# A change to a kernel

A Trainium2 kernel in raw Bass for eight cores. Each change is traced through the code before it is run; then its result is given, and at the end why.

## The inputs

From the reference program:

~~~python
kernel_name = 'mk_seq_preln_d1_jaxref_1024_9df861'
~~~

The reference program's inputs, by name, type and shape, before any split over the cores:

~~~text
L0_attn_x: float32 [4, 4096, 1024]
L0_attn_W_qkv: float32 [3072, 1024]
L0_attn_conv_w: float32 [3072, 1, 4]
L0_attn_W_z: float32 [1024, 1024]
L0_attn_W_b: float32 [16, 1024]
L0_attn_W_a: float32 [16, 1024]
L0_attn_dt_bias: float32 [16]
L0_attn_A_log: float32 [16]
L0_attn_W_out: float32 [1024, 1024]
L0_ffn_G1_R: float32 [1, 32, 4, 32]
L0_ffn_G2_R: float32 [4, 16, 1, 16]
L0_ffn_G1_I: float32 [1, 32, 4, 32]
L0_ffn_G2_I: float32 [4, 16, 1, 16]
L0_ffn_bias_real: float32 [512]
L0_ffn_bias_imag: float32 [512]
~~~

## The kernel

This version passes the check below. Parts that the changes do not touch are left out, as marked.

~~~python
import numpy as np
import contextlib
import concourse.bass as bass
import concourse.mybir as mybir
F32 = mybir.dt.float32
BF16 = mybir.dt.bfloat16
AF = mybir.ActivationFunctionType
ALU = mybir.AluOpType
H, HD, D, CDIM = 16, 64, 1024, 3072
TT = 512
SPLIT = 5
MASKNEG = -57344.0
NW, NB, NK, NR = 6, 6, 3, 4
def host_prep(inputs):
    f = lambda k: np.asarray(inputs[k], np.float32)
# ... lines 16 to 20 left out
    wall = np.concatenate([W_qkv, W_z], 0)
    wcat = np.ascontiguousarray(
        wall.reshape(32, 128, 8, 128).transpose(0, 3, 2, 1).reshape(32, 128, 1024))
    wout = np.ascontiguousarray(
        W_out.T.reshape(8, 128, 1024).transpose(1, 0, 2).reshape(128, 8192))
    wab = np.ascontiguousarray(
        np.concatenate([W_a, W_b], 0).reshape(32, 8, 128).transpose(2, 1, 0).reshape(128, 256))
    cw = np.ascontiguousarray(
        conv_w[:, 0, :].reshape(24, 128, 4).transpose(1, 0, 2).reshape(128, 96))
    p = np.arange(128)
    r = p % 32
    isa = (r < 16).astype(np.float32)
    hh = r % 16
    prow = np.zeros((128, 2), np.float32)
    prow[:, 0] = np.where(isa > 0, dtb[hh], 0.0)
    prow[:, 1] = np.where(isa > 0, alog[hh], 0.0)
    sel = np.zeros((128, 128), np.float32)
    mask32 = np.zeros((128, 32), np.float32)
    for q in range(128):
        if r[q] < 16:
# ... lines 41 to 46 stand in the diff
            bones32[par * 64:(par + 1) * 64, cc, 2 * cc + par] = 1.0
    bones = np.kron(np.eye(2, dtype=np.float32), np.ones((64, 64), np.float32))
    stc = np.zeros((73, 512), np.float32)
    stc[0:3] = 1.0
    stc[9:] = np.tile(np.repeat(np.eye(64, dtype=np.float32), 2, axis=1), (1, 4))
    mvc = np.zeros((73, 2, 512), np.float32)
    mvc[3:6, 0] = -1.0
    mvc[6:9, 1] = -1.0
    mvc[9:] = np.tile(np.where(np.arange(128)[None, :] < 2 * np.arange(64)[:, None],
                               np.float32(MASKNEG), np.float32(0.0)), (1, 4))[:, None, :]
    def g1cols(R, I):
        out = np.zeros((2, 4, 8, 2, 4, 2, 32), np.float32)
        for k, G in enumerate((R, I)):
            g = np.transpose(G[0], (1, 2, 0)).reshape(4, 4, 8, 32).transpose(0, 2, 1, 3)
            for h in range(2):
                out[k, :, :, h, :, h ^ k, :] = g
        return out.reshape(64, 512)
    def g2rows(R, I):
        return np.concatenate([np.repeat(np.transpose(G[:, :, 0, :], (0, 1, 2)).reshape(4, 256), 8, axis=0)
# ... lines 66 to 72 stand in the diff
        stc=stc, mvc=mvc.reshape(73, 1024),
        biasri=np.concatenate([br, bi]).reshape(1, 1024),
        g1=g1cols(f("L0_ffn_G1_R"), f("L0_ffn_G1_I")),
        g2=g2rows(f("L0_ffn_G2_R"), f("L0_ffn_G2_I")),
        gsel=np.tile(np.eye(8, dtype=np.float32), (8, 1)),
    )
    common = {k: np.ascontiguousarray(v, dtype=np.float32) for k, v in common.items()}
    in_maps = []
    for core in range(8):
        b, half = core // 2, core % 2
        m = dict(common)
        m["x"] = np.ascontiguousarray(x[b])
        m["half"] = np.array([[half]], np.int32)
# ... lines 86 to 88 left out
class Plan:
    def __init__(self, npre, nown):
# ... lines 91 to 93 left out
        for u in range(self.nt):
            self.uses += [(u, K_ + i) for i in range(8)]
            for i in range(8):
                self.uses += [(u, V_ + i), (u, Q_ + i), (u, Z_ + i)] if self.own(u) else [(u, V_ + i)]
# ... lines 98 to 130 left out
        self.bank = {}
    def own(self, u):
        return self.npre <= u < self.nt
    def o(self, u):
        return u - self.npre
# ... lines 136 to 147 left out
def build_program():
    nc = bass.Bass("TRN2", target_bir_lowering=False)
    es = contextlib.ExitStack()
    def din(name, shape):
        return nc.dram_tensor(name, list(shape), F32, kind="ExternalInput").ap()
    def dint(name, shape, dt):
        return nc.dram_tensor(name, list(shape), dt, kind="Internal").ap()
    d_x = din("x", [8 * TT, D])
    d_half = nc.dram_tensor("half", [1, 1], mybir.dt.int32, kind="ExternalInput").ap()
    d_w = din("wcat", [32, 128, 1024])
    d_wout = din("woutd", [128, 8192])
    d_wab = din("wab", [128, 256])
    d_cw = din("cw", [128, 96])
# ... lines 161 to 166 stand in the diff
    d_i128 = din("i128", [128, 128])
    d_stc = din("stc", [73, 512])
    d_mvc = din("mvc", [73, 1024])
    d_bias = din("biasri", [1, 1024])
    d_g1 = din("g1", [64, 512])
    d_g2 = din("g2", [64, 256])
    d_gsel = din("gsel", [64, 8])
    y = nc.dram_tensor("y", [SPLIT * TT, D], F32, kind="ExternalOutput").ap()
    wscr = dint("wscr", [32, 128, 1024], BF16)
    ascr = dint("ascr", [SPLIT, 2, 4, 32, 3, 128], BF16)
    escr = dint("escr", [SPLIT, 16, 4, 128], BF16)
    sb = lambda name, shape, dt=BF16: es.enter_context(nc.sbuf_tensor(name, shape, dt))[:]
# ... lines 179 to 201 left out
    S_f = sb("s_S", [128, 8, 64], F32)
    S_0 = sb("s_S0", [128, 8, 64])
    Sx = [sb(f"s_Sx{i}", [128, 3, 64], F32) for i in range(2)]
    Sb = [sb(f"s_Sb{i}", [128, 3, 64]) for i in range(2)]
# ... lines 206 to 211 left out
    gA = sb("s_gA", [128, 256], F32)
    gEK = gx[:, 0:128]
    gEA = sb("s_gEA", [128, 128])
    a3 = [sb(f"s_a3{i}", [128, 3, 128]) for i in range(2)]
    tmpA = sb("s_tmpA", [128, 128], F32)
    ekT = [sb(f"s_ekT{i}", [128, 64], F32) for i in range(2)]
    gam = [sb(f"s_gam{i}", [128, 32], F32) for i in range(2)]
    gcol = sb("s_gcol", [128, 1], F32)
    rhs32 = sb("s_rhs32", [128, 32], F32)
    bnA = sb("s_bnA", [128, 2, 16], F32)
    bnB = sb("s_bnB", [128, 4, 16], F32)
    wab = sb("s_wab", [128, 8, 32])
# ... lines 224 to 229 stand in the diff
    bones32 = sb("s_bones32", [128, 8, 32])
    i128f = sb("s_i128f", [128, 128], F32)
    i128b = sb("s_i128b", [128, 128])
    biasb = sb("s_biasb", [128, 1024])
    cst = sb("s_cst", [128, 4], F32)
    fg1, fg2, fsel = rr[0:64, 0:512], rr[0:64, 512:768], rr[0:64, 768:776]
    fl = [x2[2 + i][0:64, :].rearrange("p (e d g) -> p e d g", e=8, d=8) for i in range(2)]
    pRG = es.enter_context(nc.psum_tensor("pRG", [128, 2048], F32))[:]
    pR = [pRG[:, 512 * i:512 * i + 512] for i in range(4)]
    pG = es.enter_context(nc.psum_tensor("pG", [128, 512], F32))[:]
    pA = es.enter_context(nc.psum_tensor("pA", [128, 1024], F32))[:]
    pO = es.enter_context(nc.psum_tensor("pO", [128, 512], F32))[:]
    sems = {}
    def sem(name):
        if name not in sems:
            sems[name] = es.enter_context(nc.semaphore(name))
        return sems[name]
# ... lines 247 to 255 left out
    def tensor_program(p):
        pe = nc.tensor
        NPRE, NOWN, NT = p.npre, p.nown, p.nt
# ... lines 259 to 273 left out
        def first_turn(m):
# ... lines 275 to 278 left out
            for dc in range(8):
                ins = pe.transpose(out=pb[:, chunk(dc)], in_=lnx[m % 2][:, chunk(dc)], identity=i128b)
            ins.then_inc(sem("pe_first"), 1)
        def proj(u, cc):
            i = p.wpos[(u, cc)]
            pe.wait_ge(sem(p.wload[i][0]), p.wload[i][1])
            if p.own_halo(u, cc):
# ... lines 286 to 288 left out
                for dc in range(8):
                    ins = pe.matmul(ps[:, 0:4], wr[i % NW][:, chunk(dc)], lhalo[:, dc, :],
                                    start=(dc == 0), stop=(dc == 7))
                ins.then_inc(sem("pe_ownhalo"), 1)
# ... lines 293 to 296 left out
            for dc in range(8):
                ins = pe.matmul(ps, wr[i % NW][:, chunk(dc)], lnxT[u % 2][:, dc, :],
                                start=(dc == 0), stop=(dc == 7))
            ins.then_inc(sem("pe_proj"), 1)
        def conv(u, cc):
# ... lines 302 to 306 left out
            if i < 8 or u <= NPRE:
                pe.wait_ge(sem("v_diag"), p.diags.index(cc) + 1)
            ps = ring(("conv", u, cc), "a_silu", i + 1)
            for tap in range(4):
                ins = pe.matmul(ps, dg[:, cc, chunk(tap)], pre[:, i % NB, tap:tap + 512],
                                start=(tap == 0), stop=(tap == 3))
            ins.then_inc(sem("pe_conv"), 1)
        def ksum(u, j):
# ... lines 315 to 320 left out
            for c in range(4):
                ins = pe.matmul(pG[32 * c:32 * c + 32, 256:384], bones32[:, j, :],
                                ksq[k % NK][:, chunk(c)], start=(j == 0), stop=(j == 7),
                                tile_position=(0, 32 * c))
            ins.then_inc(sem("pe_ksum"), 1)
        def gates_ab(u):
# ... lines 327 to 331 left out
            else:
                pe.wait_ge(sem("v_gam"), u)
            for ab in range(2):
                for dc in range(8):
                    for c in range(4):
                        ins = pe.matmul(pG[32 * c:32 * c + 16, 128 * ab:128 * ab + 128],
                                        wab[:, dc, 16 * ab:16 * ab + 16], lnxT[u % 2][:, dc, chunk(c)],
                                        start=(dc == 0), stop=(dc == 7), tile_position=(0, 32 * c))
            ins.then_inc(sem("pe_gab"), 1)
        def gates_turn(u):
            pe.wait_ge(sem("a_ek"), u + 1)
            pe.wait_ge(sem("v_rhs"), u + 1)
# ... lines 344 to 346 left out
            pe.transpose(out=pG[:, 384:512], in_=gEK, identity=i128f)
            pe.matmul(pG[:, 0:32], sel, rhs32, start=True, stop=True).then_inc(sem("pe_gturn"), 1)
        def decay(u, i):
# ... lines 350 to 354 left out
            for c in range(4):
                ins = pe.matmul(pA[:, c * 256:(c + 1) * 256], st[k % 2][:, chunk(c)], m4[:, c],
                                start=(c % 2 == 0), stop=(c % 2 == 1))
            ins.then_inc(sem("pe_decay"), 1)
        def qk(u, i):
            k = 8 * p.o(u) + i
            pe.wait_ge(sem("a_silu"), p.silu(u, Q_ + i))
            both("v_p", k + 1)
            for c in range(4):
                for par in range(2):
                    rows = slice(par * 64, par * 64 + 64)
                    ins = pe.matmul(pA[:, par * 512 + c * 128:par * 512 + (c + 1) * 128],
# ... lines 367 to 384 stand in the diff
            ins.then_inc(sem("pe_state"), 1)
        def attend(u, i):
            k, a = 8 * p.o(u) + i, 8 * u + i
            pe.wait_ge(sem("v_p"), k + 1)
# ... lines 389 to 395 stand in the diff
                              vt[a % NR][:, c, par * 64:par * 64 + 64],
                              dsb[k % 2][:, par * 512 + c * 128:par * 512 + (c + 1) * 128],
                              start=(c == 0), stop=False, tile_position=(0, par * 64))
            for c in range(4):
                for par in range(2):
                    rows = slice(par * 64, par * 64 + 64)
                    s_in = S_0[rows, i, :] if c == 0 else Sb[k % 2][rows, c - 1, :]
                    ins = pe.matmul(pO[rows, chunk(c)], s_in, eb[rows, i, chunk(c)],
                                    start=False, stop=(c == 3),
                                    tile_position=(par * 64, par * 64))
            ins.then_inc(sem("pe_attend"), 1)
        def sums(u, k):
# ... lines 408 to 414 left out
            for e in range(2):
                pe.matmul(pA[:, e * 512:(e + 1) * 512], bones, osq[e], start=True, stop=False)
                ins = pe.matmul(pA[:, e * 512:(e + 1) * 512], bonesq, qsq[:, e, :],
                                start=False, stop=True)
            ins.then_inc(sem("pe_ss"), 1)
        def out_part(u, c, hf, ps, a, b):
            for cc in range(a, b):
                if c == 0 and hf == 0 and cc % 2 == 0:
                    pe.wait_ge(sem("v_gated"), 4 * p.o(u) + cc // 2 + 1)
                ins = pe.matmul(ps, og[:, cc, chunk(c)], wout[:, cc, hf * 512:(hf + 1) * 512],
                                start=(cc == 0), stop=(cc == 7))
            if b == 8:
                ins.then_inc(sem("pe_out"), 1)
# ... lines 428 to 440 left out
        def ffn(u, c):
# ... lines 442 to 446 left out
            for hf in range(2):
                ps = ring(("ffn", u, c, hf), "v_y", 2 * n + hf + 1)
                for dk in range(8):
                    ins = pe.matmul(ps, ln2T[n % 2][:, dk, :], wbig[:, dk, hf * 512:(hf + 1) * 512],
                                    start=(dk == 0), stop=(dk == 7))
                ins.then_inc(sem("pe_ffn"), 1)
        for m in range(4):
            first_turn(m)
        for u in range(NT):
            late = u - 1 if p.own(u - 1) else None
# ... lines 457 to 470 left out
            elif u > 0:
                state(u - 1, 5)
            conv(u, K_)
            proj(u, K_ + 2)
            if u == 0:
                unfold(4)
                unfold(5)
            conv(u, K_ + 1)
            if late is not None:
                qk(late, 6)
            elif u > 0:
                state(u - 1, 6)
            proj(u, K_ + 3)
            if u == 0:
                unfold(6)
                unfold(7)
            conv(u, K_ + 2)
            ksum(u, 0)
            if late is not None:
                state(late, 6)
                qk(late, 7)
            elif u > 0:
                state(u - 1, 7)
            proj(u, K_ + 4)
            if u == 0:
                unfold(8)
                unfold(9)
            conv(u, K_ + 3)
            ksum(u, 1)
# ... lines 500 to 518 left out
            if u == 0:
                unfold(14)
                unfold(15)
            conv(u, K_ + 6)
            ksum(u, 4)
            conv(u, K_ + 7)
            ksum(u, 5)
            if late is not None:
                sums(late, 3)
            if not p.own(u):
                proj(u, V_)
# ... lines 530 to 535 stand in the diff
                gates_turn(u)
                for i in range(3, 8):
                    proj(u, V_ + i)
                    conv(u, V_ + i - 1)
                    state(u, i - 3)
                conv(u, V_ + 7)
                continue
            for k in range(4):
                a, b = 2 * k, 2 * k + 1
                if k >= 2:
                    sums(u, k - 2)
# ... lines 547 to 588 left out
        u = NT - 1
# ... lines 590 to 612 left out
    def scalar_program(p):
        act = nc.scalar
        NPRE, NOWN, NT = p.npre, p.nown, p.nt
        def rstd(bn, done, val):
            act.activation(out=bn[:, :, 14:15], in_=bn[:, :, 13:14], func=AF.Ln,
                           bias=EPS5).then_inc(sem(done), 1)
            act.wait_ge(sem(done), val + 1)
            act.activation(out=bn[:, :, 15:16], in_=bn[:, :, 14:15], func=AF.Exp,
                           scale=-0.5).then_inc(sem(done), 1)
        def ln1_rstd(m):
            if m >= 4 * NT:
# ... lines 624 to 638 left out
        def first_copy(m):
            act.wait_ge(sem("pe_first"), m + 1)
            act.copy(out=lnxT[0][:, :, chunk(m)],
                     in_=pR[p.bank[("first", m)]].bitcast(BF16).rearrange("p (a b) -> p a b", a=8)
                     ).then_inc(sem("a_first"), 1)
        def pre_copy(u, cc):
# ... lines 645 to 651 left out
            act.copy(out=pre[:, i % NB, 3:515], in_=pR[p.bank[(u, cc)]]).then_inc(sem("a_pre"), 1)
        def silu_k(u, j):
            i, k = p.dpos[(u, K_ + j)], 8 * u + j
            act.wait_ge(sem("pe_conv"), i + 1)
            if u > 0:
                act.wait_ge(sem(f"kturn{(k - 8) % NR}"), 16 * ((k - 8) // NR + 1))
                if p.own(u - 1):
# ... lines 659 to 682 left out
        def silu_z(u, j):
            k = 8 * p.o(u) + j
            act.wait_ge(sem("pe_proj"), p.wpos[(u, Z_ + j)] + 1)
            if k >= NR:
                act.wait_ge(sem("v_og"), k - NR + 1)
            act.activation(out=zp[k % NR], in_=pR[p.bank[(u, Z_ + j)]],
                           func=AF.Silu).then_inc(sem("a_z"), 1)
        def unfold(e):
            act.wait_ge(sem("pe_unfold"), e + 1)
            act.copy(out=wbig.rearrange("p r (f e) -> p e r f", e=16)[:, e],
                     in_=pR[p.bank[("unfold", e)]].rearrange("p (r f) -> p r f", r=8)
                     ).then_inc(sem("a_unfold"), 1)
        def gates_ab(u):
            act.wait_ge(sem("pe_gab"), u + 1)
            if u == 0:
                act.wait_ge(sem("c_prow"), 16)
            else:
                act.wait_ge(sem("pe_gturn"), u)
            act.activation(out=gx[:, 0:128], in_=pG[:, 0:128], func=AF.Exp, bias=prow[:, 0:1])
            act.activation(out=gx[:, 128:256], in_=pG[:, 128:256], func=AF.Exp,
                           scale=-1.0).then_inc(sem("a_gab"), 1)
            act.wait_ge(sem("a_gab"), u + 1)
            act.activation(out=gx, in_=gx, func=AF.Ln, bias=ONE).then_inc(sem("a_gln"), 1)
        def gates_last(u):
# ... lines 707 to 713 stand in the diff
                        act.wait_ge(sem(f"ekeep{c}"), 16 * p.o(u))
                act.activation(out=gEA, in_=gA[:, 0:128], func=AF.Exp).then_inc(sem("a_ea"), 1)
        def gates_k(u):
            act.wait_ge(sem("pe_ksum"), 8 * u + 8)
            act.wait_ge(sem("v_cum"), u + 1)
            act.activation(out=gx[:, 0:128], in_=pG[:, 256:384], func=AF.Ln,
# ... lines 720 to 726 stand in the diff
            if k >= 2:
                act.wait_ge(sem("pe_attend"), k - 1)
            act.activation(out=dsb[k % 2].rearrange("p (r c t) -> p c r t", r=2, c=4),
                           in_=pA.rearrange("p (c r t) -> p c r t", c=4, r=2),
                           func=AF.Exp).then_inc(sem("a_dexp"), 1)
        def square(u, i):
            k = 8 * p.o(u) + i
            act.wait_ge(sem("pe_attend"), k + 1)
            if k >= 2:
                act.wait_ge(sem("pe_ss"), k // 2)
            act.activation(out=osq[k % 2], in_=pO, func=AF.Square).then_inc(sem("a_osq"), 1)
# ... lines 738 to 744 left out
        def norms(u, k):
# ... lines 746 to 751 left out
            act.activation(out=rr, in_=pA, func=AF.Ln, scale=1.0 / 64,
                           bias=EPS11).then_inc(sem("a_r"), 1)
            act.wait_ge(sem("a_r"), 2 * g + 1)
            act.activation(out=rr, in_=rr, func=AF.Exp, scale=-0.5).then_inc(sem("a_r"), 1)
# ... lines 756 to 762 left out
        first_copy(2)
        first_copy(3)
        act.wait_ge(sem("c_prow"), 16)
        act.activation(out=prow[:, 3:4], in_=prow[:, 1:2], func=AF.Exp).then_inc(sem("a_coef"), 1)
        for u in range(NT):
            late = u - 1 if p.own(u - 1) else None
            m = 4 * (u + 1)
            gates_ab(u)
            if late is not None:
                norms(late, 2)
# ... lines 773 to 779 stand in the diff
            if u == 0:
                unfold(3)
            silu_k(u, 0)
            if u == 0:
                unfold(5)
            silu_k(u, 1)
            pre_copy(u, K_ + 3)
            if u == 0:
                unfold(7)
            silu_k(u, 2)
# ... lines 790 to 800 left out
            silu_k(u, 5)
            if late is not None:
                square(late, 7)
            pre_copy(u, K_ + 7)
            if u == 0:
                unfold(15)
            silu_k(u, 6)
            silu_k(u, 7)
            if late is not None:
                norms(late, 3)
# ... lines 811 to 816 stand in the diff
                pre_copy(u, V_ + 3)
                silu_v(u, 2)
                silu_v(u, 3)
                pre_copy(u, V_ + 5)
                silu_v(u, 4)
                ln1_rstd(m + 2)
                silu_v(u, 5)
                pre_copy(u, V_ + 7)
                silu_v(u, 6)
                silu_v(u, 7)
# ... lines 827 to 855 left out
        u = NT - 1
# ... lines 857 to 865 left out
    def vector_program(p):
        dve = nc.vector
        NPRE, NOWN, NT = p.npre, p.nown, p.nt
        built = [0]
        def ln1_stats(m):
            if m >= 4 * NT:
# ... lines 872 to 880 left out
        def ln1_norm(m):
            if m >= 4 * NT:
# ... lines 883 to 887 left out
            dve.tensor_scalar(out=lnx[m % 2], in0=xbuf(m), scalar1=bn[:, 12:13],
                              scalar2=bn[:, 15:16], op0=ALU.subtract,
                              op1=ALU.mult).then_inc(sem("v_norm"), 1)
        def diag(n):
            while built[0] < min(n, len(p.diags)):
# ... lines 893 to 896 left out
                dve.tensor_tensor(out=dg[:, cc, :].rearrange("p (a b) -> p a b", a=4),
                                  in0=i128f[:, None, :].broadcast_to([128, 4, 128]),
                                  in1=cw[:, cc, :, None].broadcast_to([128, 4, 128]),
                                  op=ALU.mult).then_inc(sem("v_diag"), 1)
# ... lines 901 to 947 left out
        def factors():
# ... lines 949 to 951 left out
            dve.tensor_scalar(out=g4, in0=g4, scalar1=-1.0, scalar2=None,
                              op0=ALU.mult).then_inc(sem("v_factor"), 1)
            for i in range(2):
                dve.tensor_tensor(
                    out=fl[i],
                    in0=fg2[:, i * 128:(i + 1) * 128].rearrange("p (e g) -> p e g", e=8)[:, :, None, :]
                    .broadcast_to([64, 8, 8, 16]),
                    in1=fsel[:, None, :, None].broadcast_to([64, 8, 8, 16]),
                    op=ALU.mult).then_inc(sem("v_factor"), 1)
# ... lines 961 to 964 left out
                            ).then_inc(sem("v_unfold"), 1)
        def split3(src, dst, done, val):
            dve.tensor_copy(out=dst[:, 0, :], in_=src).then_inc(sem(done), 1)
            dve.wait_ge(sem(done), val + 1)
            dve.tensor_tensor(out=tmpA, in0=src, in1=dst[:, 0, :],
                              op=ALU.subtract).then_inc(sem(done), 1)
            dve.wait_ge(sem(done), val + 2)
            dve.tensor_copy(out=dst[:, 1, :], in_=tmpA).then_inc(sem(done), 1)
            dve.wait_ge(sem(done), val + 3)
            dve.tensor_tensor(out=tmpA, in0=tmpA, in1=dst[:, 1, :],
# ... lines 975 to 980 stand in the diff
                dve.wait_ge(sem("v_coef"), 1)
            dve.tensor_scalar(out=gx[:, 0:128], in0=gx[:, 0:128], scalar1=prow[:, 2:3],
                              scalar2=None, op0=ALU.mult).then_inc(sem("v_g"), 1)
            dve.wait_ge(sem("v_g"), u + 1)
            if u > 0:
                dve.wait_ge(sem("a_ek"), u)
                dve.wait_ge(sem("v_at"), u)
# ... lines 988 to 1000 stand in the diff
                if o > 0:
                    dve.wait_ge(sem("akeep"), 16 * o)
                    dve.wait_ge(sem("v_tsplit"), 5 * o)
                split3(gA[:, 0:128], a3[0], "v_asplit", 5 * o)
        def gates_k(u):
            dve.wait_ge(sem("a_gk"), u + 1)
            dve.wait_ge(sem("v_cum"), u + 1)
            dve.scalar_tensor_tensor(out=gx[:, 0:128], in0=gx[:, 0:128], scalar=0.5, op0=ALU.mult,
                                     in1=gx[:, 128:256], op1=ALU.add).then_inc(sem("v_lnk"), 1)
            dve.wait_ge(sem("v_lnk"), u + 1)
            if p.o(u) > 0:
                dve.wait_ge(sem("v_tsplit"), 5 * p.o(u))
            dve.tensor_tensor(out=gA[:, 128:256], in0=gA[:, 0:128], in1=gx[:, 0:128],
                              op=ALU.add).then_inc(sem("v_at"), 1)
            if p.own(u):
                o = p.o(u)
                dve.wait_ge(sem("v_at"), u + 1)
                dve.wait_ge(sem("v_asplit"), 5 * o + 5)
                if o > 0:
                    dve.wait_ge(sem("tkeep"), 16 * o)
                split3(gA[:, 128:256], a3[1], "v_tsplit", 5 * o)
# ... lines 1022 to 1028 stand in the diff
        def kscale(u, i):
            a = 8 * u + i
            dve.wait_ge(sem(f"kturn{a % NR}"), 16 * (a // NR + 1))
            dve.wait_ge(sem("v_gam"), u + 1)
            k4 = kt[a % NR].rearrange("p c (r d) -> p c r d", r=2)
            e3 = ekT[u % 2].rearrange("p (c h) -> p c h", c=4)[:, :, 2 * i:2 * i + 2, None]
            dve.tensor_tensor(out=k4, in0=k4, in1=e3.broadcast_to([128, 4, 2, 64]),
                              op=ALU.mult).then_inc(sem("v_kt"), 1)
        def qtil(u, k):
            g = 4 * p.o(u) + k
            dve.wait_ge(sem("a_silu"), p.silu(u, Q_ + 2 * k + 1))
            for par in range(2):
                dve.wait_ge(sem(f"eb{par}{k // 2}"), 16 * (p.o(u) + 1))
            s = 2 * g % NR
            dve.tensor_tensor(out=eb[:, 2 * k:2 * k + 2, :], in0=qp[:, s:s + 2, :],
                              in1=eb[:, 2 * k:2 * k + 2, :], op=ALU.mult).then_inc(sem("v_qt"), 1)
        def scores(u, i):
            k = 8 * p.o(u) + i
            dve.wait_ge(sem("pe_qk"), k + 1)
            dve.wait_ge(sem("g_select"), k + 1)
# ... lines 1049 to 1077 stand in the diff
            dve.wait_ge(sem("a_z"), k + 1)
            if p.o(u) > 0:
                dve.wait_ge(sem("pe_out"), 8 * p.o(u))
                dve.wait_ge(sem("v_gated"), 4 * p.o(u) - 4 + i // 2 + 1)
            dve.tensor_tensor(out=og[:, i, :], in0=pO, in1=zp[k % NR],
                              op=ALU.mult).then_inc(sem("v_og"), 1)
        def gate_norm(u, k):
            g = 4 * p.o(u) + k
            dve.wait_ge(sem("a_r"), 2 * g + 2)
            dve.wait_ge(sem("v_og"), 2 * g + 2)
            o2 = og[:, 2 * k:2 * k + 2, :]
            dve.tensor_tensor(out=o2, in0=o2, in1=rr.rearrange("p (a b) -> p a b", a=2),
                              op=ALU.mult).then_inc(sem("v_gated"), 1)
        def add_out(u, c):
# ... lines 1092 to 1096 left out
            for hf in range(2):
                half = x2[c][:, hf * 512:(hf + 1) * 512]
                dve.wait_ge(sem("pe_out"), 2 * n + hf + 1)
                dve.tensor_tensor(out=half, in0=pR[p.bank[("out", u, c, hf)]], in1=half,
                                  op=ALU.add).then_inc(sem("v_x2"), 1)
                dve.wait_ge(sem("v_x2"), 2 * n + hf + 1)
                ins = dve.bn_stats(out=bn[:, 6 * hf:6 * hf + 6], in_=half)
            ins.then_inc(sem("v_stat2"), 1)
            dve.wait_ge(sem("v_stat2"), 2 * n + 1)
            dve.bn_aggr(out=bn[:, 12:14], in_=bn[:, 0:12]).then_inc(sem("v_stat2"), 1)
        def ln2_norm(u, c, alone=False):
# ... lines 1108 to 1112 left out
            dve.tensor_scalar(out=ln2[n % 2], in0=x2[c], scalar1=bn[:, 12:13],
                              scalar2=bn[:, 15:16], op0=ALU.subtract,
                              op1=ALU.mult).then_inc(sem("v_norm2"), 1)
        def add_bias(u, c):
# ... lines 1117 to 1120 left out
            dve.tensor_tensor(out=x2[c], in0=x2[c], in1=biasb, op=ALU.add).then_inc(sem("v_bias"), 1)
        def add_ffn(u, c):
            n = 4 * p.o(u) + c
            dve.wait_ge(sem("v_bias"), n + 1)
            for hf in range(2):
                half = x2[c][:, hf * 512:(hf + 1) * 512]
                dve.wait_ge(sem("pe_ffn"), 2 * n + hf + 1)
                dve.tensor_tensor(out=half, in0=pR[p.bank[("ffn", u, c, hf)]], in1=half,
                                  op=ALU.add).then_inc(sem("v_y"), 1)
        for val, col in ((1e-5, 0), (1.0, 1), (1e-6, 2), (6.4e-11, 3)):
            dve.memset(cst[:, col:col + 1], val)
        dve.memset(pG, 0.0)
        dve.memset(S_f, 0.0)
        dve.memset(S_0, 0.0)
# ... lines 1135 to 1146 left out
        dve.wait_ge(sem("a_coef"), 1)
        dve.tensor_scalar(out=prow[:, 2:3], in0=prow[:, 3:4], scalar1=-1.0, scalar2=None,
                          op0=ALU.mult).then_inc(sem("v_coef"), 1)
        for u in range(NT):
            late = u - 1 if p.own(u - 1) else None
            m = 4 * (u + 1)
            def kpair(j):
                pre_copy(u, K_ + j)
                diag(j + 4)
            halo_in(u, K_)
            kpair(0)
# ... lines 1158 to 1166 stand in the diff
                kscale(late, 7)
                qtil(late, 3)
            halo_in(u, K_ + 2)
            kpair(2)
            if u == 0:
                unfold(2)
                unfold(4)
# ... lines 1174 to 1187 stand in the diff
                unfold(8)
            halo_out(u, K_ + 2)
            if late is not None:
                gate_z(late, 6)
            halo_in(u, K_ + 6)
            if late is not None:
                chain(late, 7)
            kpair(6)
            if u == 0:
                unfold(10)
# ... lines 1198 to 1200 left out
            if late is not None:
                gate_z(late, 7)
            diag(10)
            ln1_stats(m)
            ln1_stats(m + 1)
            halo_out(u, K_ + 6)
            if not p.own(u):
                halo_in(u, V_)
                pre_copy(u, V_)
                ln1_norm(m)
# ... lines 1211 to 1216 stand in the diff
                diag(14)
                gates_out(u)
                kscale(u, 0)
                kscale(u, 1)
# ... lines 1221 to 1244 stand in the diff
                a, b = 2 * k, 2 * k + 1
                halo_in(u, V_ + a)
                pre_copy(u, V_ + a)
                own_halo(u, Q_ + a)
                diag(16 + 2 * k + 2 if NPRE else 8 + 4 * k + 5)
                if k == 0:
                    gates_k(u)
                    if late is not None:
                        gate_norm(late, 3)
                if k >= 2:
                    gate_norm(u, k - 2)
# ... lines 1256 to 1275 left out
                diag(16 + 2 * k + 3 if NPRE else 8 + 4 * k + 6)
                if k > 0:
                    chain(u, a - 2)
# ... lines 1279 to 1288 left out
                if k > 0:
                    chain(u, b - 2)
# ... lines 1291 to 1301 left out
        u = NT - 1
# ... lines 1303 to 1307 left out
        chain(u, 6)
        scores(u, 7)
        gate_z(u, 6)
        chain(u, 7)
# ... lines 1312 to 1329 left out
    def gpsimd_program(p):
        pool = nc.gpsimd
        NPRE, NOWN, NT = p.npre, p.nown, p.nt
        def const(name, out, in_):
            pool.dma_start(out=out, in_=in_).then_inc(sem(name), 16)
# ... lines 1335 to 1353 left out
        def eb_load(u, h):
# ... lines 1355 to 1357 left out
            if o > 0:
                pool.wait_ge(sem("pe_attend"), 8 * o - 4 + 4 * h)
            for par in range(2):
                src = escr[o].rearrange("h c t -> h (c t)")[8 * h + par:8 * h + 8:2, :]
                pool.dma_start(out=eb[par * 64:(par + 1) * 64, 4 * h:4 * h + 4, :],
                               in_=src[None, :, :].broadcast_to([64, 4, TT])
                               ).then_inc(sem(f"eb{par}{h}"), 16)
# ... lines 1365 to 1369 left out
        def exponents(u, i):
# ... lines 1371 to 1377 left out
            for par in range(2):
                pool.dma_start(out=mv[k % 2][0:3, par * 512:(par + 1) * 512]
                               .rearrange("s (c t) -> s c t", c=4),
                               in_=ascr[o, 0][:, 2 * i + par].rearrange("c s t -> s c t")
                               ).then_inc(sem(f"mv{k % 2}"), 16)
            pool.wait_ge(sem("tkeep"), 16 * (o + 1))
            pool.dma_start(out=st[k % 2][3:9, :].rearrange("q (c t) -> q c t", c=4),
                           in_=ascr[o, 1][:, 2 * i:2 * i + 2].rearrange("c h s t -> (h s) c t")
                           ).then_inc(sem(f"st{k % 2}"), 16)
        def select(u, i):
            k = 8 * p.o(u) + i
            d3 = dsb[k % 2].rearrange("p (a b) -> p a b", a=8)
            pool.wait_ge(sem("a_dexp"), k + 1)
            pool.affine_select(out=d3, in_=d3, pattern=[[0, 8], [1, 128]], compare_op=ALU.is_ge,
# ... lines 1392 to 1404 stand in the diff
        zero_reg = pool.to_reg(0.0)
        pool.wait_ge(sem("v_init"), 1)
        pool.wait_ge(sem("x2"), 16)
        for i in range(1, NW):
            w_load(-1, i)
        const("c_bones", bones, d_bones)
        const("c_bonesq", bonesq, d_bonesq)
        for u in range(NT):
            late = u - 1 if p.own(u - 1) else None
            w_load(u, K_)
            if u == 0:
                for e in range(2):
                    const(f"c_st{e}", st[e], d_stc)
                    const(f"c_mv{e}", mv[e], d_mvc)
            if u == NPRE and NPRE:
                m = 4 * u - 1
                pool.wait_ge(sem(p.turned(m)[0]), p.turned(m)[1])
                pool.tensor_copy(out=lhalo, in_=lnxT[(u - 1) % 2][:, :, 508:512]
                                 ).then_inc(sem("g_lhalo"), 1)
            if late is not None:
                select(late, 6)
                select(late, 7)
            if p.own(u):
# ... lines 1428 to 1440 stand in the diff
            if late is not None:
                state_copy(late, 6)
            w_load(u, K_ + 6)
            w_load(u, K_ + 7)
            if late is not None:
                state_copy(late, 7)
            if p.own(u):
                eb_load(u, 1)
            if u == max(NPRE - 1, 0):
                const("c_bias", biasb, d_bias.broadcast_to([128, 1024]))
# ... lines 1451 to 1458 stand in the diff
            for k in range(4):
                a, b = 2 * k, 2 * k + 1
                w_load(u, V_ + a)
                if k == 0:
                    t_keep(u)
                if k > 0:
                    select(u, a - 2)
                w_load(u, Q_ + a)
                if k > 0:
                    select(u, b - 2)
# ... lines 1469 to 1473 left out
                if k > 0:
                    state_copy(u, a - 2)
                w_load(u, Z_ + b)
                if k > 0:
                    state_copy(u, b - 2)
            if u == 0 and NPRE == 0:
                const("c_wout", wout.rearrange("p a b -> p (a b)"), d_wout)
        u = NT - 1
        select(u, 6)
        select(u, 7)
    def sync_program(p):
        sp = nc.sync
        NPRE, NOWN, NT = p.npre, p.nown, p.nt
        def const(name, out, in_):
            sp.dma_start(out=out, in_=in_).then_inc(sem(name), 16)
        def x_load(m):
            if m >= 4 * NT:
# ... lines 1491 to 1510 left out
        def x_turn(m):
            if m >= 4 * NT:
# ... lines 1513 to 1517 left out
            if NPRE and u == NPRE + 1:
# ... lines 1519 to 1522 left out
        def k_turn(u, i):
            a = 8 * u + i
            sp.wait_ge(sem("a_silu"), p.silu(u, K_ + i))
            if a >= NR:
                sp.wait_ge(sem("pe_state"), a - NR + 1)
            sp.dma_start_transpose(out=kt[a % NR], in_=kp[:, i, :]).then_inc(sem(f"kturn{a % NR}"), 16)
        def v_turn(u, i):
            a = 8 * u + i
            sp.wait_ge(sem("a_silu"), p.silu(u, V_ + i))
            if a >= NR:
                k = a - NR - 8 * NPRE
                if k >= 0:
                    sp.wait_ge(sem("pe_attend"), k + 1)
                else:
                    sp.wait_ge(sem("pe_state"), a - NR + 1)
            sp.dma_start_transpose(out=vt[a % NR], in_=vp[a % 2]).then_inc(sem(f"vturn{a % NR}"), 16)
        def xr_load(u, c):
# ... lines 1540 to 1542 left out
            elif c < 2:
# ... lines 1544 to 1552 left out
            sp.dma_start_transpose(out=ln2T[n % 2], in_=ln2[n % 2]).then_inc(sem(f"x2turn{n % 2}"), 16)
        def y_store(u, c):
            n = 4 * p.o(u) + c
            sp.wait_ge(sem("v_y"), 2 * n + 2)
            sp.dma_start(out=y[n * 128:(n + 1) * 128, :], in_=x2[c]).then_inc(sem(f"yout{c}"), 16)
        x_load(1)
        const("c_i128f", i128f, d_i128)
        const("c_cw", cw.rearrange("p a b -> p (a b)"), d_cw)
        x_load(2)
        const("c_prow", prow[:, 0:2], d_prow)
# ... lines 1563 to 1568 stand in the diff
        x_load(5)
        const("c_g1", fg1, d_g1)
        const("c_g2", fg2, d_g2)
        const("c_gsel", fsel, d_gsel)
        for u in range(NT):
            late = u - 1 if p.own(u - 1) else None
            m = 4 * (u + 1)
            weights(u, K_)
            if u > 0 and late is None:
                k_turn(u - 1, 7)
# ... lines 1579 to 1584 left out
            if not p.own(u):
# ... lines 1586 to 1630 left out
        u = NT - 1
# ... lines 1632 to 1661 left out
def kernel(**inputs):
# ... lines 1663 to 1665 left out
    out = np.empty((4, 4096, 1024), np.float32)
    cut = SPLIT * TT
    for core in range(8):
# ... lines 1669 to 1674 left out
~~~

## The check

Each version is built for the chip and then run in the instruction-level simulator with its race detector on. The run must end, and the outputs must be finite and agree with the reference within bounds. A version can fail by a data race, a semaphore race, a deadlock, NaN or inf, wrong values, a read of memory that it has not written, or a refusal by the build. The simulator fills memory that was never written with NaN and refuses most reads of bytes that still belong to an earlier tile.

## Change 1, to the kernel above

~~~diff
--- before.py
+++ after.py
@@ -41,6 +41,10 @@
             par = r[q] % 2
             sel[q, par * 64:(par + 1) * 64] = 1.0
             mask32[q, (q // 32) * 8 + r[q] // 2] = 1.0
+    sufm = np.zeros((128, 128), np.float32)
+    for q in range(128):
+        for c in range(q // 32 + 1):
+            sufm[q, 32 * c + r[q]] = 1.0
     bones32 = np.zeros((128, 8, 32), np.float32)
     for cc in range(8):
         for par in range(2):
@@ -66,7 +70,7 @@
                                for G in (R, I)], 0)
     common = dict(
         wcat=wcat, woutd=wout, wab=wab, cw=cw, prow=prow,
-        sel=sel, mask32=mask32,
+        sel=sel, mask32=mask32, sufm=sufm,
         bones=bones, bonesq=bones * 0.004096,
         bones32=bones32.reshape(128, 256),
         i128=np.eye(128, dtype=np.float32),
@@ -161,6 +165,7 @@
     d_prow = din("prow", [128, 2])
     d_sel = din("sel", [128, 128])
     d_mask32 = din("mask32", [128, 32])
+    d_sufm = din("sufm", [128, 128])
     d_bones = din("bones", [128, 128])
     d_bonesq = din("bonesq", [128, 128])
     d_bones32 = din("bones32", [128, 256])
@@ -224,6 +229,8 @@
     cw = sb("s_cw", [128, 24, 4], F32)
     prow = sb("s_prow", [128, 4], F32)
     sel = sb("s_sel", [128, 128], F32)
+    sufm = sb("s_sufm", [128, 128], F32)
+    gsuf = sb("s_gsuf", [128, 1], F32)
     mask32 = sb("s_mask32", [128, 32], F32)
     bones = sb("s_bones", [128, 128])
     bonesq = sb("s_bonesq", [128, 128])
@@ -367,18 +374,24 @@
                                     kp[rows, i, chunk(c)], qp[rows, k % NR, chunk(c)],
                                     start=True, stop=True, tile_position=(par * 64, 0))
             ins.then_inc(sem("pe_qk"), 1)
+        def suffix(u):
+            pe.wait_ge(sem("v_cum"), u + 1)
+            if u == 0:
+                pe.wait_ge(sem("c_sufm"), 16)
+            pe.matmul(pG[:, 32:33], sufm, gA[:, 127:128], start=True, stop=True
+                      ).then_inc(sem("pe_suffix"), 1)
         def state(u, i):
-            a = 8 * u + i
+            a, k = 8 * u + i, 8 * p.o(u) + i
             pe.wait_ge(sem(f"vturn{a % NR}"), 16 * (a // NR + 1))
             pe.wait_ge(sem("v_kt"), a + 1)
-            if a > 0:
-                if i > 0 and p.own(u) or i == 0 and p.own(u - 1):
-                    pe.wait_ge(sem("v_og"), a - 8 * NPRE)
-                else:
-                    pe.wait_ge(sem("v_chain"), 4 * a)
+            if k > 0:
+                pe.wait_ge(sem("v_og"), k)
+            elif i == 0 and u > 0:
+                pe.wait_ge(sem("v_tile"), 2 * u)
             for c in range(4):
+                col = c if p.own(u) else i
                 for par in range(2):
-                    ins = pe.matmul(pO[par * 64:par * 64 + 64, c * 64:(c + 1) * 64],
+                    ins = pe.matmul(pO[par * 64:par * 64 + 64, col * 64:(col + 1) * 64],
                                     kt[a % NR][:, c, par * 64:par * 64 + 64],
                                     vt[a % NR][:, c, par * 64:par * 64 + 64],
                                     start=(c == 0), stop=(c == 3), tile_position=(0, par * 64))
@@ -389,7 +402,7 @@
             pe.wait_ge(sem("v_qt"), k // 2 + 1)
             pe.wait_ge(sem("v_sb"), k + 1)
             if u > 0:
-                pe.wait_ge(sem("g_s0"), (8 if NPRE else 0) + k - 8 + 1)
+                pe.wait_ge(sem("g_s0"), max((1 if NPRE else 0) + k - 7, 1))
             for c in range(4):
                 for par in range(2):
                     pe.matmul(pO[par * 64:par * 64 + 64, chunk(c)],
@@ -530,6 +543,7 @@
                 ksum(u, 6)
                 proj(u, V_ + 1)
                 ksum(u, 7)
+                suffix(u)
                 conv(u, V_)
                 proj(u, V_ + 2)
                 conv(u, V_ + 1)
@@ -707,7 +721,14 @@
             act.wait_ge(sem("v_cum"), u + 1)
             if u > 0:
                 act.wait_ge(sem("v_rhs"), u)
-            act.activation(out=gcol, in_=gA[:, 127:128], func=AF.Exp).then_inc(sem("a_gcol"), 1)
+            if not p.own(u):
+                act.wait_ge(sem("pe_suffix"), u + 1)
+                if u > 0:
+                    act.wait_ge(sem("a_ek"), u)
+                act.copy(out=gsuf, in_=pG[:, 32:33]).then_inc(sem("a_suffix"), 1)
+                act.wait_ge(sem("a_suffix"), u + 1)
+            act.activation(out=gcol, in_=gA[:, 127:128] if p.own(u) else gsuf,
+                           func=AF.Exp).then_inc(sem("a_gcol"), 1)
             if p.own(u):
                 if p.o(u) > 0:
                     for c in range(4):
@@ -720,7 +741,7 @@
                            bias=EPS6).then_inc(sem("a_gk"), 1)
             act.wait_ge(sem("v_at"), u + 1)
             act.activation(out=gEK, in_=gA[:, 128:256], func=AF.Exp, scale=-1.0,
-                           bias=gA[:, 127:128]).then_inc(sem("a_ek"), 1)
+                           bias=gA[:, 127:128] if p.own(u) else gsuf).then_inc(sem("a_ek"), 1)
         def decay(u, i):
             k = 8 * p.o(u) + i
             act.wait_ge(sem("pe_decay"), k + 1)
@@ -773,7 +794,8 @@
                 decay(late, 6)
                 decay(late, 7)
                 q_squares(late, 3)
-            gates_last(u)
+            if p.own(u):
+                gates_last(u)
             if u == 0:
                 unfold(1)
             pre_copy(u, K_ + 1)
@@ -811,6 +833,7 @@
             if not p.own(u):
                 ln1_rstd(m)
                 pre_copy(u, V_ + 1)
+                gates_last(u)
                 gates_k(u)
                 silu_v(u, 0)
                 silu_v(u, 1)
@@ -975,6 +998,14 @@
                               op=ALU.subtract).then_inc(sem(done), 1)
             dve.wait_ge(sem(done), val + 4)
             dve.tensor_copy(out=dst[:, 2, :], in_=tmpA).then_inc(sem(done), 1)
+        def gates_rhs(u):
+            dve.wait_ge(sem("a_gcol"), u + 1)
+            if u == 0:
+                dve.wait_ge(sem("c_mask32"), 16)
+            else:
+                dve.wait_ge(sem("pe_gturn"), u)
+            dve.tensor_scalar(out=rhs32, in0=mask32, scalar1=gcol, scalar2=None,
+                              op0=ALU.mult).then_inc(sem("v_rhs"), 1)
         def gates_cum(u):
             dve.wait_ge(sem("a_gln"), u + 1)
             if u == 0:
@@ -988,13 +1019,6 @@
             dve.tensor_tensor_scan(out=gA[:, 0:128], data0=ONE.broadcast_to([128, 128]),
                                    data1=gx[:, 0:128], initial=0.0, op0=ALU.mult,
                                    op1=ALU.add).then_inc(sem("v_cum"), 1)
-            dve.wait_ge(sem("a_gcol"), u + 1)
-            if u == 0:
-                dve.wait_ge(sem("c_mask32"), 16)
-            else:
-                dve.wait_ge(sem("pe_gturn"), u)
-            dve.tensor_scalar(out=rhs32, in0=mask32, scalar1=gcol, scalar2=None,
-                              op0=ALU.mult).then_inc(sem("v_rhs"), 1)
             if p.own(u):
                 o = p.o(u)
                 dve.wait_ge(sem("v_cum"), u + 1)
@@ -1022,7 +1046,10 @@
         def gates_out(u):
             dve.wait_ge(sem("pe_gturn"), u + 1)
             if u >= 2:
-                dve.wait_ge(sem("v_chain"), 32 * (u - 1))
+                if p.own(u - 2):
+                    dve.wait_ge(sem("v_chain"), 32 * (p.o(u) - 1))
+                else:
+                    dve.wait_ge(sem("v_tile"), 2 * (u - 1))
             dve.tensor_copy(out=ekT[u % 2].rearrange("p (c h) -> p c h", c=4),
                             in_=pG[:, 384:512].rearrange("p (c r) -> p c r", c=4)[:, :, 0:16])
             dve.tensor_copy(out=gam[u % 2], in_=pG[:, 0:32]).then_inc(sem("v_gam"), 1)
@@ -1049,29 +1076,40 @@
             dve.tensor_tensor(out=dsb[k % 2], in0=pA, in1=dsb[k % 2],
                               op=ALU.mult).then_inc(sem("v_p"), 1)
         def chain(u, i):
-            a, k = 8 * u + i, 8 * p.o(u) + i
-            dve.wait_ge(sem("pe_state"), a + 1)
+            k = 8 * p.o(u) + i
+            dve.wait_ge(sem("pe_state"), 8 * u + i + 1)
             dve.wait_ge(sem("v_gam"), u + 1)
-            if a >= 8 and k >= 0:
-                dve.wait_ge(sem("g_s0"), (8 if NPRE else 0) + k - 7)
+            if u > 0:
+                dve.wait_ge(sem("g_s0"), max((1 if NPRE else 0) + k - 7, 1))
             if k >= 2:
                 dve.wait_ge(sem("v_sb"), k - 1)
-            if a > 0:
-                dve.wait_ge(sem("v_chain"), 4 * a)
+            if k > 0:
+                dve.wait_ge(sem("v_chain"), 4 * k)
+            elif NPRE:
+                dve.wait_ge(sem("v_tile"), 2 * NPRE)
             for c in range(4):
                 if c > 0:
-                    dve.wait_ge(sem("v_chain"), 4 * a + c)
+                    dve.wait_ge(sem("v_chain"), 4 * k + c)
                 dve.scalar_tensor_tensor(
-                    out=S_f[:, i, :] if c == 3 else Sx[a % 2][:, c, :],
-                    in0=S_f[:, i, :] if c == 0 else Sx[a % 2][:, c - 1, :],
+                    out=S_f[:, i, :] if c == 3 else Sx[k % 2][:, c, :],
+                    in0=S_f[:, i, :] if c == 0 else Sx[k % 2][:, c - 1, :],
                     scalar=gam[u % 2][:, 8 * c + i:8 * c + i + 1],
                     in1=pO[:, c * 64:(c + 1) * 64], op0=ALU.mult,
                     op1=ALU.add).then_inc(sem("v_chain"), 1)
-            if p.own(u):
-                dve.wait_ge(sem("v_chain"), 4 * a + 3)
-                if k >= 2:
-                    dve.wait_ge(sem("pe_attend"), k - 1)
-                dve.tensor_copy(out=Sb[k % 2], in_=Sx[a % 2]).then_inc(sem("v_sb"), 1)
+            dve.wait_ge(sem("v_chain"), 4 * k + 3)
+            if k >= 2:
+                dve.wait_ge(sem("pe_attend"), k - 1)
+            dve.tensor_copy(out=Sb[k % 2], in_=Sx[k % 2]).then_inc(sem("v_sb"), 1)
+        def chain_tile(u):
+            dve.wait_ge(sem("pe_state"), 8 * u + 8)
+            dve.wait_ge(sem("v_gam"), u + 1)
+            if u > 0:
+                dve.wait_ge(sem("v_tile"), 2 * u)
+            dve.tensor_tensor(out=S_f, in0=S_f, in1=gam[u % 2][:, 0:8, None].broadcast_to([128, 8, 64]),
+                              op=ALU.mult).then_inc(sem("v_tile"), 1)
+            dve.wait_ge(sem("v_tile"), 2 * u + 1)
+            dve.tensor_tensor(out=S_f, in0=pO.rearrange("p (a b) -> p a b", a=8), in1=S_f,
+                              op=ALU.add).then_inc(sem("v_tile"), 1)
         def gate_z(u, i):
             k = 8 * p.o(u) + i
             dve.wait_ge(sem("a_osq"), k + 1)
@@ -1158,9 +1196,10 @@
             if u == 0:
                 unfold(0)
             gates_cum(u)
+            if p.own(u):
+                gates_rhs(u)
             if u > 0 and not p.own(u - 1):
                 kscale(u - 1, 7)
-                chain(u - 1, 5)
             if late is not None:
                 gate_norm(late, 2)
                 kscale(late, 6)
@@ -1174,14 +1213,12 @@
             halo_out(u, K_)
             if late is not None:
                 scores(late, 6)
-            elif u > 0:
-                chain(u - 1, 6)
             halo_in(u, K_ + 4)
             if late is not None:
                 chain(late, 6)
                 scores(late, 7)
             elif u > 0:
-                chain(u - 1, 7)
+                chain_tile(u - 1)
             kpair(4)
             if u == 0:
                 unfold(6)
@@ -1211,6 +1248,7 @@
                 ln1_norm(m + 1)
                 diag(12)
                 halo_in(u, V_ + 2)
+                gates_rhs(u)
                 gates_k(u)
                 pre_copy(u, V_ + 2)
                 halo_out(u, V_)
@@ -1221,24 +1259,19 @@
                 halo_in(u, V_ + 4)
                 pre_copy(u, V_ + 4)
                 halo_out(u, V_ + 2)
-                chain(u, 0)
                 ln1_stats(m + 2)
                 ln1_stats(m + 3)
                 kscale(u, 2)
                 kscale(u, 3)
                 diag(16)
                 halo_in(u, V_ + 6)
-                chain(u, 1)
                 pre_copy(u, V_ + 6)
                 halo_out(u, V_ + 4)
                 kscale(u, 4)
-                chain(u, 2)
                 ln1_norm(m + 2)
                 ln1_norm(m + 3)
                 kscale(u, 5)
-                chain(u, 3)
                 kscale(u, 6)
-                chain(u, 4)
                 halo_out(u, V_ + 6)
                 continue
             for k in range(4):
@@ -1392,13 +1425,15 @@
                                fill=zero_reg, base=0, channel_multiplier=-1
                                ).then_inc(sem("g_select"), 1)
         def state_copy(u, i):
-            if u == NT - 1 or u < NPRE - 1:
+            if u == NT - 1:
                 return
-            a, k = 8 * u + i, 8 * p.o(u) + i
-            pool.wait_ge(sem("v_chain"), 4 * a + 4)
-            if k >= 0:
-                pool.wait_ge(sem("pe_attend"), k + 1)
+            k = 8 * p.o(u) + i
+            pool.wait_ge(sem("v_chain"), 4 * k + 4)
+            pool.wait_ge(sem("pe_attend"), k + 1)
             pool.tensor_copy(out=S_0[:, i, :], in_=S_f[:, i, :]).then_inc(sem("g_s0"), 1)
+        def state_first():
+            pool.wait_ge(sem("v_tile"), 2 * NPRE)
+            pool.tensor_copy(out=S_0, in_=S_f).then_inc(sem("g_s0"), 1)
         const("c_wab", wab.rearrange("p a b -> p (a b)"), d_wab)
         w_load(-1, 0)
         const("c_bones32", bones32.rearrange("p a b -> p (a b)"), d_bones32)
@@ -1428,13 +1463,10 @@
                 a_keep(u)
             w_load(u, K_ + 1)
             w_load(u, K_ + 2)
-            if u > 0 and late is None:
-                state_copy(u - 1, 5)
-                state_copy(u - 1, 6)
             w_load(u, K_ + 3)
             w_load(u, K_ + 4)
-            if u > 0 and late is None:
-                state_copy(u - 1, 7)
+            if u == NPRE > 0:
+                state_first()
             if p.own(u):
                 eb_load(u, 0)
             w_load(u, K_ + 5)
@@ -1451,8 +1483,6 @@
             if not p.own(u):
                 for i in range(8):
                     w_load(u, V_ + i)
-                    if i >= 3:
-                        state_copy(u, i - 3)
                 if u == NPRE - 1:
                     const("c_wout", wout.rearrange("p a b -> p (a b)"), d_wout)
                 continue
@@ -1563,6 +1593,8 @@
         x_load(3)
         const("c_sel", sel, d_sel)
         const("c_mask32", mask32, d_mask32)
+        if NPRE:
+            const("c_sufm", sufm, d_sufm)
         w_keep(0)
         w_keep(1)
         x_load(4)
~~~

### Trace

1. Hunks in order.
- Host: new `sufm` [128,128] in `common`, `d_sufm`, SBUF `sufm` and `gsuf` (516 bytes per partition).
- PE: `suffix` writes `pG[:, 32:33]` and raises `pe_suffix`; `state` gets new waits and, on pre tiles, column `i` of `pO`; `attend` has a new `g_s0` value; one call follows `ksum(u, 7)`.
- ACT: `gates_last` copies to `gsuf` (`a_suffix`) and moves next to `gates_k` on pre tiles; the bias of `gEK` becomes `gsuf` there.
- DVE: `gates_rhs` is split off; `gates_out` has new waits; `chain` counts by `k`; `chain_tile` with `v_tile` replaces the pre-tile chains.
- Pool: `state_first` replaces the pre-tile `state_copy` calls. SP: `c_sufm` load.

2. Arithmetic of the suffix. Out row m = 32c+r sums q over chunks q//32 >= c with the same r, so `gsuf` is the sum of chunk totals from c to the tile end. `gcol = exp(gsuf)`, and `mask32` sends chunk 0 to columns 0..7, so `gam[:, 0:8]` is the whole-tile decay of head pairs 0..7. `gEK = exp(gsuf - cum - lnk)` is each key's decay to the tile end. S = S*gam + sum of the four chunk products is therefore the four-step chain unrolled. Values agree.

3. Are the unused rows (r >= 16) finite? `prow` is 0 there, so the gate is about -0.69 per step on tile 0, chunk total about -89, suffix down to about -355; its exp is 0. `suffix` writes all 128 rows of column 32, while `gates_ab` rewrites only 16 of each 32, so the next tile reads a negative number there: exp gives about 0, Ln(0+1) gives 0. Finite, and `sel` is zero for these rows.

4. `pG` is one bank. `suffix` has `start=True`, which per the Trainium skill's PSUM page clears the bits of the whole bank on the written quadrants. Is a group open? The call follows `ksum(u, 7)`, whose `stop=(j == 7)` ended the accumulation; the `gates_ab` groups ended before `v_cum`. Cleared bits leave the data intact, so ACT's later read of columns 256:384 is right.

5. Bank ordering around `suffix`. Earlier ACT reads of `pG` carry `a_gab`, then `a_gln`, then DVE `v_cum`, on which `suffix` waits. DVE's read in `gates_out(u-1)` is ordered by `pe.wait_ge(sem("v_gam"), u)` in `gates_ab`. The next ACT read is the copy after `pe_suffix >= u+1`, then the Ln of `gates_k`. The next PE write, `gates_turn`, waits `a_ek` u+1, behind both. No collision.

6. `gsuf` and `gA` reuse. The copy waits `a_ek` u, so the previous bias read is over, and its own `a_suffix` u+1 before use. Scan u+1 overwrites `gA` after `a_ek` u+1, which follows `pe_suffix` u+1, so the PE has read column 127. `pe_suffix` and `a_suffix` rise once per pre tile, from tile 0 upward, matching u+1.

7. `gates_rhs` moved: can it deadlock? On a pre tile ACT reaches `gates_last` after `pre_copy(u, V_ + 1)`; this needs the PE through `proj(u, V_ + 1)`, `ksum(u, 7)` and `suffix`, whose `v_cum` came early in the tile. DVE then takes `gates_rhs` (needs `a_gcol` u+1) and `gates_k` (`a_gk`), and ACT needs `v_at` from DVE `gates_k`. ACT issues `a_gcol` and `a_gk` before its `v_at` wait, so there is no cycle. The PE's `gates_turn` waits `v_rhs` and `a_ek` afterwards. DVE's two `ln1_norm` calls precede `gates_rhs`, and ACT's `ln1_rstd(m)` precedes `gates_last`. `rhs32` keeps its `pe_gturn` u and `gcol` its `v_rhs` u. With no pre tile `suffix` never runs and `c_sufm` is neither loaded nor awaited.

8. `state` on pre tiles. Head pair i uses columns 64i..64i+63, 512 in all, one bank. Per head and par, c=0 starts and c=1..3 accumulate on set bits; the next head's start clears bits of finished heads only. k is negative for u < NPRE, so only i=0 waits: `v_tile >= 2u`, the end of `chain_tile(u-1)`. For u = 0 nothing has used `pO`. For the first own tile k=0 it waits 2*NPRE; own k=1 waits `v_og` 1; with no pre tiles, k=8 waits 8. The removed `v_chain` waits protected `pO` from being overwritten before DVE read it; pre heads no longer share columns, and on pre tiles DVE reads `pO` only in `chain_tile`, after all eight, so `v_tile` suffices.

9. `chain_tile(u)` waits `pe_state >= 8u+8`: the eight head pairs, 7 being issued before `proj(u+1, K_ + 4)`, and DVE is at the same place as the former `chain(u - 1, 7)`, after `kscale(u - 1, 7)`. The multiply raises `v_tile` to 2u+1, awaited before the add, which ends at 2u+2. The add has one PSUM input; `gam` broadcasts [128,8,1] to 64. `S_f` has no Pool reader in pre tiles, and its memset precedes later DVE work that `pe_state` depends on through `v_kt`.

10. `gates_out` guards `gam[u % 2]` and `ekT` from tile u-2. Tile 2: `v_tile` 2, the end of tile 0. Tile NPRE+1: tile NPRE-1 is pre, `v_tile` 2*NPRE. Tile NPRE+2: `v_chain` 32*(2-1) = 32, the first own tile's 8 head pairs of 4. Right at each border.

11. `chain` on own tiles. k=0 starts from `v_chain` 0 and waits `v_tile` 2*NPRE. For k=1 it waits 4, for c=1 then 5, and `Sb` waits 4k+3, the three `Sx` writes. Parity of k equals that of a. The reuse guard `v_sb >= k-1` remains. Unprinted uses of `v_chain` cannot be judged here.

12. `g_s0` with pre tiles: `state_first` makes 1, copy j makes j+2. Head k=8 needs copy 0, count 2: max(1+8-7,1) = 2. k=7 gives max(1,1) = 1, the first copy. Without pre tiles copy j makes j+1, and k=8 needs 1: max(1,1) = 1. k=15 gives 8, right. `chain` therefore cannot overwrite `S_f` before Pool reads it, and `attend` reads a landed `S_0`.

13. Does `state_first` block Pool? It stands after `w_load(u, K_ + 4)`, where `state_copy(u - 1, 7)` stood, and needs `chain_tile(u-1)`, which needs only PE work before `proj(u, K_ + 4)`. Loads through that point are already issued. It writes `S_0` after `v_tile`, hence after the memset, and before any `attend`. Later `state_copy` calls are for own tiles only, so `pe_attend` k+1 is positive.

14. Legality: `suffix` is fp32 in SBUF, N=1, output at a 4-byte column in PSUM; `sel` with `rhs32` is already an fp32 product. ACT may read PSUM and take a [128,1] bias. The SBUF total cannot be formed from printed lines; the two new tensors hold 516 bytes per partition.

15. No fault was found. The riskiest access is the PE write to `pG[:, 32:33]` beside gate and norm data in the same bank, closed by the `v_cum` wait and by `act.wait_ge(sem("pe_suffix"), u + 1)` before ACT reads. What remains open are unseen uses of renumbered semaphores and free SBUF. The forecast is a pass.

Verdict before the run: it passes the check (chance of passing: 84 in 100).

### Result

The version passed the check. It also gave the right result on a Trainium2 chip.

## Why change 1 passed

A near version failed with a data race:

~~~text
PsumBankConflict: PSUM bank conflict (core 0): Activation READ(pG) and the earlier PE WRITE(pG) both use PSUM bank 4, partitions 0-31, and nothing orders them: the earlier instruction is PE instruction #254 and engine Activation is only synchronized with PE instructions through #253.
Prior Instruction I-12283 :  PE Matmult out=[dt.float32@pG_set+256:[[512, 32], [1, 128]]] in=[dt.bfloat16@s_ksq1_set:[[512, 128], [1, 128]], dt.bfloat16@s_bones32_set+224:[[256, 128], [1, 32]]] start_tensor_calc=False stop_tensor_calc=True tile_size=(128, 32) tile_position=(0, 0) 
[cut]
~~~

From that version to this one:

~~~diff
--- before.py
+++ after.py
@@ -498,6 +498,4 @@
                 unfold(6)
                 unfold(7)
-            if not p.own(u):
-                suffix(u)
             conv(u, K_ + 2)
             ksum(u, 0)
@@ -546,4 +544,5 @@
                 proj(u, V_ + 1)
                 ksum(u, 7)
+                suffix(u)
                 conv(u, V_)
                 proj(u, V_ + 2)
~~~

The hardest place is bank `pG`, which holds the gate columns, the key norms at `256:384` and the new suffix column 32. ACT reads the suffix with `act.copy(out=gsuf, in_=pG[:, 32:33])` as soon as `pe_suffix` reaches u+1. In this version `suffix(u)` stands after `ksum(u, 7)`, so that one wait also covers every norm write of the tile. The next PE write to `pG` is in `gates_turn`, which waits `a_ek` u+1.

The near version issued `suffix(u)` before `conv(u, K_ + 2)` and `ksum(u, 0)`. The count then said nothing of the later norm writes. The message names #254: output `pG_set+256`, `bones32_set+224` (224/32 = 7), start False and stop True, so it is the first matmul of `ksum(u, 7)`. ACT was ordered through #253 only, likely the end of `proj(u, V_ + 1)`, awaited by `pre_copy(u, V_ + 1)`. Of the printed ACT reads of `pG`, only the `gsuf` copy fits: the reads in `gates_ab` wait `pe_gab` and, after tile 0, `pe_gturn`, and the later `pG[:, 256:384]` read waits `pe_ksum` 8u+8.

Different columns do not help: the Trainium skill's PSUM page and the message both treat bank and partitions as the unit.

The trace in hindsight. The forecast was right. Steps 4 and 5 decided it: step 4 places the call after `ksum(u, 7)`, and step 5 puts the copy behind `pe_suffix` and `gates_turn` behind `a_ek`. Step 5 did not spell out that the same wait must cover the eight `ksum` writes, which is what the near version lacked. The recounts hold: `g_s0` 2 at k=8 with pre tiles, `v_tile` 2 at tile 2, `v_chain` 32 at tile NPRE+2, growth 512 + 4 = 516 bytes. Step 13 rested partly on left-out lines, as the body of `halo_in` ahead of `chain_tile` is not printed. The run settles the two doubts left in step 15, unseen uses of the renumbered semaphores and SBUF space, and the chip gave the right result.

To carry over. When a matmul result is added to a PSUM bank that already has other writers, check that the wait before its ACT read covers every earlier-running PE write to that bank and those partitions, at whatever columns. Where that wait is on the new matmul's own increment, the place of the new matmul in PE order decides what it covers.
